# A change to a kernel

A Trainium2 kernel in raw Bass for eight cores. Each change is traced through the code before it is run; then its result is given, and at the end why.

## The inputs

The reference program's inputs, by name, type and shape, before any split over the cores:

~~~text
L0_attn_x: float32 [4, 4096, 1024]
L0_attn_wq: float32 [1024, 1024]
L0_attn_wk: float32 [256, 1024]
L0_attn_wv: float32 [256, 1024]
L0_attn_wo: float32 [1024, 1024]
L0_attn_q_norm_w: float32 [64]
L0_attn_k_norm_w: float32 [64]
L0_ffn_W_r: float32 [1024, 1024]
L0_ffn_W_k: float32 [1024, 1024]
L0_ffn_W_v: float32 [1024, 1024]
L0_ffn_mu_r: float32 [1024]
L0_ffn_mu_k: float32 [1024]
~~~

## The kernel

This version passes the check below. Parts that the changes do not touch are left out, as marked.

~~~python
import numpy as np
import concourse.bass as bass
import concourse.mybir as mybir
from concourse.bass_utils import run_bass_kernel_spmd
F32 = mybir.dt.float32
AF = mybir.ActivationFunctionType
ALU = mybir.AluOpType
D = 1024
NCH = 8
NH = 16
HD = 64
B, L = 4, 4096
CORE_T = 2048
HALO = 16
TILE = 512
NT = CORE_T // TILE
TT = TILE + HALO
BLOCKS = [(0, 112), (112, 112), (224, 112), (336, 112), (448, 64)]
NSTEP = 2 * len(BLOCKS)
NU = 11
NLOAD = 22
NEG = -1e30
SHIFT = 8.0
# ... lines 24 to 45 left out
QA11, QA12, QA22, QS3, QS1, QS2, QS4 = range(7)
KQ, QM, QL, F0, F1, R0, R1, O0, O1, W0, W1 = range(NU)
XN, XK, XR, AT, KA = range(5)
PROD = [XN, XN, XN, XK, XK, XR, XR, AT, AT, KA, KA]
LOADS = [[0, 1], [2, 3], [4], [6, 7], [8, 9], [10, 11], [12, 13], [14, 15], [16, 17], [18, 19], [20, 21]]
VLOAD = 5
def build_program():
    nc = bass.Bass("TRN2", target_bir_lowering=False, dynamic_dma_scratch_size=1024)
    xin = nc.dram_tensor("xin", [D, CORE_T + HALO], F32, kind="ExternalInput").ap()
    yout = nc.dram_tensor("yout", [D, CORE_T], F32, kind="ExternalOutput").ap()
    w_all = nc.dram_tensor("w_all", [NLOAD * 128, 2048], F32, kind="ExternalInput").ap()
    c_mask = nc.dram_tensor("c_mask", [128, 1792], F32, kind="ExternalInput").ap()
    c_blk = nc.dram_tensor("c_blk", [128, 128], F32, kind="ExternalInput").ap()
    c_selq = nc.dram_tensor("c_selq", [128, 64], F32, kind="ExternalInput").ap()
    c_selqt = nc.dram_tensor("c_selqt", [128, 256], F32, kind="ExternalInput").ap()
    c_vec = nc.dram_tensor("c_vec", [128, 32], F32, kind="ExternalInput").ap()
    sb = lambda name, shape: nc.alloc_sbuf_tensor(name, shape, F32).ap()
    pm = lambda name, shape: nc.alloc_psum_tensor(name, shape, F32).ap()
# ... lines 64 to 68 left out
    tbufs = [sb("tbuf0", [128, 4096]), sb("tbuf1", [128, 4096])]
    wslots = [sb("wslot0", [128, 3584]), sb("wslot1", [128, 3584]),
              sb("wslot2", [128, 3584]), sb("wslot3", [128, 3584])]
    p1bufs = [sb("p1buf0", [128, 512]), sb("p1buf1", [128, 512])]
    u2buf = sb("u2buf", [128, 512])
    u3buf = sb("u3buf", [128, 512])
    kbuf = sb("kbuf", [128, 2 * TT])
    vbuf = sb("vbuf", [128, 5 * 256])
    pbuf = sb("pbuf", [128, 2 * 1024])
    rden = sb("rden", [128, 448])
    ksq = sb("ksq", [128, 2 * TILE])
# ... lines 80 to 91 left out
    onesd = sb("onesd", [128, 128])
# ... lines 93 to 96 left out
    psD = [pm("psD0", [128, 512]), pm("psD1", [128, 512]), pm("psD2", [128, 512]), pm("psD3", [128, 512])]
    SCALE, EPS_LN, EPS_RMS, ZERO, FIRST = (vec[:, i:i + 1] for i in range(5))
    QNW, KNW = vec[:, 5:6], vec[:, 6:7]
    MUR = [vec[:, 8 + i:9 + i] for i in range(NCH)]
    MUK = [vec[:, 16 + i:17 + i] for i in range(NCH)]
    v3 = lambda ap, n: ap.rearrange("p (c t) -> p c t", t=n)
# ... lines 103 to 106 left out
    RAW = {XN: xn3[:, :, HALO:TT], XK: xkr3, XR: xry3, AT: qbuf3, KA: kact3}
    def tparts(tt, prod):
        t4 = tbufs[(5 * tt + prod) % 2].rearrange("p (k c t) -> p k c t", k=4, c=4)
        t3 = t4[:, 2] if prod == XN else RAW[prod][:, 0:4, 256:512]
        return t4[:, 0], t4[:, 1], t3, t4[:, 3]
    sqparts = [kact, tbufs[1]]
    def quarter(j, row, col):
        tok = slice(256 * col, 256 * col + 256)
        if j == KQ:
            ktok = slice(HALO + 256 * col, HALO + 256 * col + 256)
            return [(0, 256, kbuf3[:, row:row + 1, ktok]), (256, 512, qbuf3[:, 4 * row:4 * row + 1, tok])]
        if j == QM:
            return [(0, 512, qbuf3[:, 4 * row + 1:4 * row + 3, tok])]
        if j == QL:
            return [(0, 256, qbuf3[:, 4 * row + 3:4 * row + 4, tok])]
        if j in (F0, F1):
            return [(0, 512, kact3[:, 4 * row + 2 * (j - F0):4 * row + 2 * (j - F0) + 2, tok])]
        if j in (R0, R1):
            return [(0, 512, xkr3[:, 4 * row + 2 * (j - R0):4 * row + 2 * (j - R0) + 2, tok])]
        return [(0, 512, ct3[:, 2 * row:2 * row + 2, tok])]
    width = lambda j: 256 * len(LOADS[j])
    sem = lambda name: nc.semaphore(name).__enter__()
# ... lines 129 to 132 left out
    s_s12, s_s34 = sem("s12"), sem("s34")
    s_free = [sem("free%d" % i) for i in range(4)]
    s_p1, s_p6, s_p2, s_p7, s_p4, s_p3 = (sem(n) for n in ("p1", "p6", "p2", "p7", "p4", "p3"))
    s_p1c, s_u2, s_u3, s_c22, s_c11 = (sem(n) for n in ("p1c", "u2", "u3", "c22", "c11"))
    s_t = sem("tparts")
    s_xsq, s_sums, s_stat = sem("xsq"), sem("sums"), sem("stat")
    s_msq, s_var, s_std, s_xn = sem("msq"), sem("var"), sem("std"), sem("xn")
    s_lnsq, s_lnadd = sem("lnsq"), sem("lnadd")
    s_ksq, s_kss, s_kstd, s_kn = sem("ksq"), sem("kss"), sem("kstd"), sem("kn")
# ... lines 142 to 148 left out
    PARTS = [(0, HALO + 256), (HALO + 256, 256)]
    PART_PS = [(psS[:, 0:HALO + 256], psS[:, 512:768 + HALO]), (psN[:, 0:256], psO[:, 0:256])]
    order = []
    for tt in range(NT):
# ... lines 153 to 156 left out
    BANK = {job: (i % 4, i // 4) for i, job in enumerate(order)}
    def sync_program(e):
        def load_w(tt, pos):
            n = NLOAD * tt + pos
            dst = wslots[n % 4][:, 0:2048]
            e.dma_start(out=dst, in_=w_all[128 * pos:128 * pos + 128, :]).then_inc(s_w[n % 4], 16)
        xin3 = xin.rearrange("(c p) t -> p c t", p=128)
        yout3 = yout.rearrange("(c p) t -> p c t", p=128)
        for h, (lo, n) in enumerate(PARTS):
# ... lines 166 to 179 left out
        for tt in range(NT):
# ... lines 181 to 232 left out
    def tensor_program(e):
        def bank(job):
            b, n = BANK[job]
            if n > 0:
                e.wait_ge(s_free[b], n)
            return psD[b]
        def product(tt, j, group, quad, rhs, first):
            ps = psD[BANK[group, tt, j][0]]
            for i, pos in enumerate(LOADS[j]):
                slot = wslots[(NLOAD * tt + pos) % 4]
                for c in range(4):
                    mm = e.matmul(ps[:, 256 * i:256 * i + 256],
                                  slot[:, 512 * quad + 128 * c:512 * quad + 128 * c + 128], rhs[:, c, :],
                                  start=(first and i == 0 and c == 0), stop=(c == 3), skip_group_check=True)
            return mm
        def front(tt, j):
            prod = PROD[j]
            bank(("G1", tt, j))
            if tt == 0 and j == KQ:
                e.wait_ge(s_wa, 32)
            else:
                for pos in LOADS[j]:
                    n = NLOAD * tt + pos
                    e.wait_ge(s_w[n % 4], 16 * (n // 4 + 1))
            if j == KQ:
                e.wait_ge(s_xn, 2 * tt + 1)
            elif j == F0:
                e.wait_ge(s_xk, tt + 1)
            elif j == R0:
                e.wait_ge(s_xr, tt + 1)
            elif j == O0:
                e.wait_ge(s_att, NSTEP * tt + NSTEP)
            elif j == W0:
                e.wait_ge(s_kact, 4 * tt + 4)
            product(tt, j, "G1", QA11, RAW[prod][:, 0:4, 0:256], True).then_inc(s_p1, 1)
        def weighed(tt, j):
            return (NLOAD - 1) * tt + LOADS[j][-1] + (1 if j <= QL else 0)
        def p6(tt, j):
            t = 4 * (5 * tt + PROD[j])
            bank(("G2", tt, j))
            e.wait_ge(s_s12, weighed(tt, j))
            e.wait_ge(s_t, t + 2)
            product(tt, j, "G2", QS2, tparts(tt, PROD[j])[1], True).then_inc(s_p6, 1)
        def p5(tt, j):
            bank(("G3", tt, j))
            product(tt, j, "G3", QS1, tparts(tt, PROD[j])[0], True)
        def p2(tt, j):
            if j == KQ:
                e.wait_ge(s_xn, 2 * tt + 2)
            e.wait_ge(s_p1c, NU * tt + j + 1)
            product(tt, j, "G1", QA12, RAW[PROD[j]][:, 4:8, 0:256], False).then_inc(s_p2, 1)
        def p7(tt, j):
            e.wait_ge(s_u2, NU * tt + j + 1)
            e.wait_ge(s_t, 4 * (5 * tt + PROD[j]) + 3)
            e.wait_ge(s_s34, weighed(tt, j))
            product(tt, j, "G2", QS3, tparts(tt, PROD[j])[2], False).then_inc(s_p7, 1)
        def p4(tt, j):
            e.wait_ge(s_u3, NU * tt + j + 1)
            e.wait_ge(s_t, 4 * (5 * tt + PROD[j]) + 4)
            product(tt, j, "G2", QA22, tparts(tt, PROD[j])[3], False).then_inc(s_p4, 1)
        def p3(tt, j):
            e.wait_ge(s_c22, NU * tt + j + 1)
            product(tt, j, "G3", QS4, RAW[PROD[j]][:, 4:8, 256:512], False).then_inc(s_p3, 1)
        def values_mm(tt, g):
            qoff, qlen = BLOCKS[g]
            ps = bank(("V", tt, g))
            n = NLOAD * tt + VLOAD
            wv = wslots[n % 4]
            if g == 0:
                e.wait_ge(s_w[n % 4], 16 * (n // 4 + 1))
            for ci in range(NCH):
                mm = e.matmul(ps[0:qlen + HALO, 0:256], xnc(ci, qoff, qlen + HALO),
                              wv[:, 256 * ci:256 * ci + 256], start=(ci == 0), stop=(ci == NCH - 1))
            mm.then_inc(s_vmm, 1)
        def scores(tt, st):
            qoff, qlen = BLOCKS[st // 2]
            kw, pair = qlen + HALO, st % 2
            if st == 0:
                e.wait_ge(s_qn, 8 * tt + 8)
                e.wait_ge(s_kn, tt + 1)
            if tt + st > 0:
                e.wait_ge(s_mask, NSTEP * tt + st)
            for par in range(2):
                q4 = qbuf3[64 * par:64 * par + 64, pair:8:2, qoff:qoff + qlen]
                mm = e.matmul(psS[0:kw, 512 * par:512 * par + 4 * qlen],
                              kbuf[64 * par:64 * par + 64, TT * pair + qoff:TT * pair + qoff + kw],
                              q4, start=True, stop=True)
            mm.then_inc(s_s, 1)
        def weigh(tt, st):
            qoff, qlen = BLOCKS[st // 2]
            kw, pair = qlen + HALO, st % 2
            e.wait_ge(s_exp, NSTEP * tt + st + 1)
            if st == 0:
                e.wait_ge(s_v, tt + 1)
            if tt + st > 0:
                e.wait_ge(s_att, NSTEP * tt + st)
            for par in range(2):
                p4 = pbuf[0:kw, 1024 * (st % 2) + 448 * par:1024 * (st % 2) + 448 * par + 4 * qlen]
                e.matmul(psN[64 * par:64 * par + 64, 0:4 * qlen],
                         vbuf[0:kw, 256 * (st // 2) + 128 * pair + 64 * par:256 * (st // 2) + 128 * pair + 64 * par + 64],
                         p4, start=True, stop=True)
            for par in range(2):
                p4 = pbuf[0:kw, 1024 * (st % 2) + 448 * par:1024 * (st % 2) + 448 * par + 4 * qlen]
                mm = e.matmul(psO[64 * par:64 * par + 64, 0:4 * qlen], ones64[0:kw, :],
                              p4, start=True, stop=True)
            mm.then_inc(s_pv, 1)
        def attend(tt, st):
            if st + 1 < NSTEP:
                scores(tt, st + 1)
            weigh(tt, st)
        e.wait_ge(s_init, 1)
        for h, (lo, n) in enumerate(PARTS):
            for ci in range(NCH):
                e.wait_ge(s_xsq, NCH * h + ci + 1)
                e.matmul(PART_PS[h][1], onesd[:, :], sqparts[h][:, n * ci:n * ci + n],
# ... lines 348 to 351 left out
        for tt in range(NT):
# ... lines 353 to 363 left out
                        mm = e.matmul(psO[:, 0:HALO], slot[:, 512 * quad + 128 * c:512 * quad + 128 * c + 128],
                                      rhs[:, c, :], start=(i == 0 and c == 0), stop=(i == 1 and c == 3))
                mm.then_inc(s_kh, 1)
            p6(tt, KQ)
            p5(tt, KQ)
            if tt > 0:
                p2(tt, KQ)
            p7(tt, KQ)
            front(tt, QM)
            p4(tt, KQ)
            p3(tt, KQ)
            if tt == 0:
                e.wait_ge(s_const, 64)
            p6(tt, QM)
            p5(tt, QM)
            for ko in range(2):
                e.wait_ge(s_ksq, tt + 1)
                e.matmul(psS[:, 512 * ko:512 * ko + 512], blk[:, :], ch(ksq, ko),
# ... lines 382 to 387 left out
            front(tt, QL)
            p4(tt, QM)
            p3(tt, QM)
            p6(tt, QL)
            p5(tt, QL)
            p2(tt, QL)
            p7(tt, QL)
            values_mm(tt, 0)
# ... lines 396 to 414 left out
            for i in range(4):
                ps = [psS[:, 0:512], psS[:, 512:1024], psN[:, :], psO[:, :]][i]
                e.matmul(ps, selqt[32 * i:32 * i + 32, 128:256], qstd[32 * i:32 * i + 32, :],
                         start=True, stop=True).then_inc(s_bco, 1)
            front(tt, F0)
            p6(tt, F0)
            scores(tt, 0)
            p5(tt, F0)
            p2(tt, F0)
            attend(tt, 0)
            p7(tt, F0)
            front(tt, F1)
            attend(tt, 1)
            p4(tt, F0)
            p3(tt, F0)
            attend(tt, 2)
            p6(tt, F1)
            p5(tt, F1)
            attend(tt, 3)
            p2(tt, F1)
            p7(tt, F1)
            attend(tt, 4)
            front(tt, R0)
            p4(tt, F1)
            attend(tt, 5)
            p3(tt, F1)
            p6(tt, R0)
            attend(tt, 6)
            p5(tt, R0)
            p2(tt, R0)
            attend(tt, 7)
            p7(tt, R0)
            front(tt, R1)
            attend(tt, 8)
            p4(tt, R0)
            p3(tt, R0)
            attend(tt, 9)
            p6(tt, R1)
            p5(tt, R1)
            p2(tt, R1)
            p7(tt, R1)
            front(tt, O0)
            p4(tt, R1)
            p3(tt, R1)
            p6(tt, O0)
            p5(tt, O0)
            p2(tt, O0)
            p7(tt, O0)
            front(tt, O1)
# ... lines 464 to 467 left out
            p4(tt, O0)
            p3(tt, O0)
            for j in (O1, W0, W1):
                p6(tt, j)
                p5(tt, j)
                p2(tt, j)
                p7(tt, j)
                if j != W1:
# ... lines 476 to 480 left out
    def vector_program(e):
        def bcast(row, n):
            return row.unsqueeze(1).broadcast_to([128, n, row.shape[1]])
        def u2(tt, j):
            w, n = width(j), NU * tt + j
            e.drain()
            e.wait_ge(s_p6, n + 1)
            e.wait_ge(s_p1c, n + 1)
            e.tensor_tensor(u2buf[:, 0:w], psD[BANK["G2", tt, j][0]][:, 0:w], p1bufs[n % 2][:, 0:w],
                            op=ALU.add).then_inc(s_u2, 1)
        def u3(tt, j):
            w, n = width(j), NU * tt + j
            e.drain()
            e.wait_ge(s_p7, n + 1)
            e.tensor_tensor(u3buf[:, 0:w], psD[BANK["G2", tt, j][0]][:, 0:w], p1bufs[n % 2][:, 0:w],
                            op=ALU.add).then_inc(s_u3, 1)
            e.drain()
            for lo, hi, dst in quarter(j, 1, 1):
                op = e.tensor_tensor(dst, v3(psD[BANK["G3", tt, j][0]][:, lo:hi], 256), v3(u3buf[:, lo:hi], 256),
                                     op=ALU.add)
            op.then_inc(s_c22, 1)
        def c21(tt, j):
            n, b = NU * tt + j, BANK["G2", tt, j][0]
            e.wait_ge(s_p4, n + 1)
            for lo, hi, dst in quarter(j, 1, 0):
                op = e.tensor_tensor(dst, v3(psD[b][:, lo:hi], 256), v3(p1bufs[n % 2][:, lo:hi], 256), op=ALU.add)
            op.then_inc(s_free[b], 1)
        def c12(tt, j):
            n, b = NU * tt + j, BANK["G3", tt, j][0]
            e.wait_ge(s_p3, n + 1)
            for lo, hi, dst in quarter(j, 0, 1):
                op = e.tensor_tensor(dst, v3(psD[b][:, lo:hi], 256), v3(u2buf[:, lo:hi], 256), op=ALU.add)
            op.then_inc(s_free[b], 1)
        def t12(tt, prod):
            raw, (t1, t2, _, _) = RAW[prod], tparts(tt, prod)
            e.tensor_tensor(t1, raw[:, 0:4, 256:512], raw[:, 0:4, 0:256], op=ALU.subtract).then_inc(s_t, 1)
            e.drain()
            e.tensor_tensor(t2, raw[:, 4:8, 256:512], t1, op=ALU.subtract).then_inc(s_t, 1)
        def t3(tt, prod):
            raw = RAW[prod]
            e.tensor_tensor(tparts(tt, prod)[2], raw[:, 4:8, 256:512], raw[:, 0:4, 256:512],
                            op=ALU.subtract).then_inc(s_t, 1)
        def t4(tt, prod):
            _, t2, _, t4_ = tparts(tt, prod)
            e.drain()
            e.tensor_tensor(t4_, RAW[prod][:, 4:8, 0:256], t2, op=ALU.subtract).then_inc(s_t, 1)
        def shift_diff(c):
            e.tensor_tensor(xry3[:, c:c + 2, :], xn3[:, c:c + 2, HALO:TT], xn3[:, c:c + 2, HALO - 1:TT - 1],
                            op=ALU.subtract)
        def mix(dst, mu, ci):
            return e.scalar_tensor_tensor(ch(dst, ci), ch(xry, ci), mu[ci], xnc(ci, HALO - 1, TILE),
                                          op0=ALU.mult, op1=ALU.add)
        def k_reciprocal(i):
            e.reciprocal(ksq[:, 256 * i:256 * i + 256], ksq[:, 256 * i:256 * i + 256])
        def v_copy(tt, g):
            b, n = BANK["V", tt, g]
            kw = BLOCKS[g][1] + HALO
            e.wait_ge(s_vmm, 5 * tt + g + 1)
            e.tensor_copy(vbuf[0:kw, 256 * g:256 * g + 256], psD[b][0:kw, 0:256]).then_inc(s_free[b], 1)
        def add_mask(tt, st):
            qlen = BLOCKS[st // 2][1]
            kw, pair = qlen + HALO, st % 2
            e.wait_ge(s_s, NSTEP * tt + st + 1)
            if NSTEP * tt + st >= 2:
                e.wait_ge(s_pv, NSTEP * tt + st - 1)
            if st < 2 and tt > 0:
                e.wait_ge(s_post, 10 * tt)
            for par in range(2):
                sc = v3(psS[0:kw, 512 * par:512 * par + 4 * qlen], qlen)
                mk = v3(mask[0:kw, 896 * pair + 448 * par:896 * pair + 448 * par + 448], 112)[:, :, 0:qlen]
                pb = v3(pbuf[0:kw, 1024 * (st % 2) + 448 * par:1024 * (st % 2) + 448 * par + 4 * qlen], qlen)
                op = e.scalar_tensor_tensor(pb, sc, SCALE[0:kw, :], mk, op0=ALU.mult, op1=ALU.add)
            op.then_inc(s_mask, 1)
        def normalise(tt, st):
            qoff, qlen = BLOCKS[st // 2]
            e.wait_ge(s_pv, NSTEP * tt + st + 1)
            e.reciprocal(rden[:, 0:4 * qlen], psO[:, 0:4 * qlen])
            e.drain()
            e.tensor_tensor(qbuf3[:, st % 2:8:2, qoff:qoff + qlen], v3(psN[:, 0:4 * qlen], qlen),
                            v3(rden[:, 0:4 * qlen], qlen), op=ALU.mult).then_inc(s_att, 1)
        def post_o(tt, j):
            if j == O0:
                e.wait_ge(s_xres, 16 * (tt + 1))
            e.drain()
            for row in range(2):
                y = xry3[:, 4 * row + 2 * (j - O0):4 * row + 2 * (j - O0) + 2, :]
                e.tensor_tensor(y, y, ct3[:, 2 * row:2 * row + 2, :], op=ALU.add).then_inc(s_post, 1)
        def post_w(tt, j, row, lo, hi):
            e.wait_ge(s_r, 4 * tt + 4)
            e.wait_ge(s_c11, 4 * tt + 2 + j - W0 + 1)
            e.drain()
            st = slice(4 * row + 2 * (j - W0), 4 * row + 2 * (j - W0) + 2)
            c = ct3[:, 2 * row:2 * row + 2, lo:hi]
            e.tensor_tensor(c, c, xkr3[:, st, lo:hi], op=ALU.mult)
            e.drain()
            e.tensor_tensor(xry3[:, st, lo:hi], xry3[:, st, lo:hi], c, op=ALU.add).then_inc(s_post, 1)
        def sums_x(i):
            x3, s3 = xn3[:, :, HALO:TT], v3(ksq, TILE)
            if i == 0:
                e.tensor_tensor(s3, x3[:, 0:2, :], x3[:, 2:4, :], op=ALU.add)
            elif i < 3:
                e.drain()
                e.tensor_tensor(s3, s3, x3[:, 2 + 2 * i:4 + 2 * i, :], op=ALU.add)
            else:
                e.drain()
                e.tensor_tensor(sumx[:, HALO:TT], ch(ksq, 0), ch(ksq, 1), op=ALU.add)
        def ln_variance(n, ps, lo, hi):
            e.wait_ge(s_msq, n)
            e.scalar_tensor_tensor(lnb[:, lo:hi], ps, EPS_LN, lna[:, lo:hi],
                                   op0=ALU.add, op1=ALU.subtract).then_inc(s_var, 1)
        def ln_centre(c0, c1, ps, lo, hi):
            x = xn3[:, c0:c1, lo:hi]
            e.tensor_tensor(x, x, bcast(ps, c1 - c0), op=ALU.subtract)
        def ln_reciprocal(n, lo, hi):
            e.wait_ge(s_std, n)
            e.reciprocal(lnb[:, lo:hi], lna[:, lo:hi])
        def ln_scale(c0, c1, lo, hi):
            x = xn3[:, c0:c1, lo:hi]
            return e.tensor_tensor(x, x, bcast(lnb[:, lo:hi], c1 - c0), op=ALU.mult)
# ... lines 600 to 619 left out
        t3(0, XN)
        t4(0, XN)
        for tt in range(NT):
            u2(tt, KQ)
            u3(tt, KQ)
            if tt > 0:
                e.wait_ge(s_y, 96 * tt)
            shift_diff(0)
            shift_diff(2)
            c21(tt, KQ)
            shift_diff(4)
            e.drain()
            mix(xkr, MUK, 0)
            c12(tt, KQ)
            shift_diff(6)
            mix(xkr, MUK, 1)
            u2(tt, QM)
            e.drain()
            for ci in range(2, 6):
                mix(xkr, MUK, ci)
            u3(tt, QM)
            for ci in range(6, 8):
                op = mix(xkr, MUK, ci)
            op.then_inc(s_xk, 1)
            c21(tt, QM)
            e.wait_ge(s_kstd, tt + 1)
            k_reciprocal(0)
            c12(tt, QM)
            u2(tt, QL)
            u3(tt, QL)
            c21(tt, QL)
            c12(tt, QL)
            v_copy(tt, 0)
            k_reciprocal(1)
# ... lines 654 to 682 left out
                                       op0=ALU.mult, op1=ALU.mult).then_inc(s_qn, 1)
            t3(tt, XK)
            t4(tt, XK)
            u2(tt, F0)
            add_mask(tt, 0)
            mix(xry, MUR, 0)
            mix(xry, MUR, 1)
            add_mask(tt, 1)
            normalise(tt, 0)
            u3(tt, F0)
            add_mask(tt, 2)
            normalise(tt, 1)
            c21(tt, F0)
            mix(xry, MUR, 2)
            mix(xry, MUR, 3)
            c12(tt, F0)
            add_mask(tt, 3)
            normalise(tt, 2)
            u2(tt, F1)
            mix(xry, MUR, 4)
            mix(xry, MUR, 5)
            add_mask(tt, 4)
            normalise(tt, 3)
            mix(xry, MUR, 6)
            mix(xry, MUR, 7).then_inc(s_xr, 1)
            e.drain()
            e.tensor_copy(xn3[:, :, 0:HALO], xn3[:, :, TILE:TT]).then_inc(s_halo, 1)
            u3(tt, F1)
            add_mask(tt, 5)
            normalise(tt, 4)
            t12(tt, XR)
            c21(tt, F1)
            add_mask(tt, 6)
            normalise(tt, 5)
            t3(tt, XR)
            t4(tt, XR)
            c12(tt, F1)
            u2(tt, R0)
            add_mask(tt, 7)
            normalise(tt, 6)
            add_mask(tt, 8)
            normalise(tt, 7)
            u3(tt, R0)
            add_mask(tt, 9)
            normalise(tt, 8)
            c21(tt, R0)
            c12(tt, R0)
            normalise(tt, 9)
            u2(tt, R1)
            e.drain()
            t12(tt, AT)
            t3(tt, AT)
            u3(tt, R1)
            if tt + 1 < NT:
                e.wait_ge(s_x, 16 * (tt + 1))
                for i in range(4):
                    sums_x(i)
            else:
                t4(tt, AT)
            c21(tt, R1)
            if tt + 1 < NT:
                e.wait_ge(s_lnsq, 2 * tt + 1)
                e.drain()
# ... lines 746 to 749 left out
                e.tensor_tensor(pbuf[:, 0:1024], pbuf[:, 0:1024], pbuf[:, 1024:2048], op=ALU.add)
                e.drain()
                e.tensor_tensor(ksq[:, :], ksq[:, :], pbuf[:, 0:1024], op=ALU.add)
            u2(tt, O0)
            if tt + 1 < NT:
                e.tensor_tensor(sumsq[:, HALO:TT], ch(ksq, 0), ch(ksq, 1), op=ALU.add).then_inc(s_sums, 1)
                t4(tt, AT)
            e.wait_ge(s_kact, 4 * tt + 4)
            t12(tt, KA)
            u3(tt, O0)
            t3(tt, KA)
            c21(tt, O0)
            if tt + 1 < NT:
                ln_variance(tt + 3, psO[:, :], HALO, TT)
            t4(tt, KA)
            c12(tt, O0)
            e.wait_ge(s_c11, 4 * tt + 1)
            post_o(tt, O0)
            u2(tt, O1)
            if tt + 1 < NT:
                ln_centre(0, 4, psN[:, :], HALO, TT)
                ln_reciprocal(tt + 3, HALO, TT)
            u3(tt, O1)
            if tt + 1 < NT:
                ln_centre(4, 8, psN[:, :], HALO, TT)
            c21(tt, O1)
            c12(tt, O1)
            e.wait_ge(s_c11, 4 * tt + 2)
            post_o(tt, O1)
            u2(tt, W0)
            if tt + 1 < NT:
                e.drain()
                ln_scale(0, 4, HALO, TT).then_inc(s_xn, 1)
                ln_scale(4, 8, HALO, TT).then_inc(s_xn, 1)
            u3(tt, W0)
            for j in (W0, W1):
                if j == W1:
                    u2(tt, j)
                    if tt + 1 < NT:
                        t12(tt + 1, XN)
                        t3(tt + 1, XN)
                        t4(tt + 1, XN)
                    u3(tt, j)
                c21(tt, j)
                post_w(tt, j, 1, 0, 512)
                post_w(tt, j, 0, 0, 256)
                c12(tt, j)
                post_w(tt, j, 0, 256, 512)
    def scalar_program(e):
        def p1_copy(tt, j):
            w, n = width(j), NU * tt + j
            e.wait_ge(s_p1, n + 1)
            e.copy(p1bufs[n % 2][:, 0:w], psD[BANK["G1", tt, j][0]][:, 0:w]).then_inc(s_p1c, 1)
        def c11(tt, j):
            n, b = NU * tt + j, BANK["G1", tt, j][0]
            e.wait_ge(s_p2, n + 1)
            if j == O0 and tt + 1 < NT:
                e.wait_ge(s_sums, tt + 1)
            if j > O0:
                e.wait_ge(s_post, 10 * tt + (2, 4, 7)[j - O1])
            for lo, hi, dst in quarter(j, 0, 0):
                op = e.copy(dst, v3(psD[b][:, lo:hi], 256))
            op.then_inc(s_free[b], 1)
            if j >= O0:
                e.drain().then_inc(s_c11, 1)
        def finished(tt, j):
            b, n = BANK["G3", tt, j]
            e.wait_ge(s_free[b], n + 1)
            e.drain()
        def exps(tt, st):
            qlen = BLOCKS[st // 2][1]
            kw = qlen + HALO
            e.wait_ge(s_mask, NSTEP * tt + st + 1)
            pb = v3(pbuf[0:kw, 1024 * (st % 2):1024 * (st % 2) + 896], 448)[:, :, 0:4 * qlen]
            bias = FIRST if tt == 0 and st < 2 else ZERO
            e.activation(pb, pb, AF.Exp, bias=bias[0:kw, :]).then_inc(s_exp, 1)
        def square_relu(tt, j):
            finished(tt, j)
            for row in range(2):
                k = kact3[:, 4 * row + 2 * (j - F0):4 * row + 2 * (j - F0) + 2, :]
                e.activation(k, k, AF.Relu)
                e.drain()
                e.activation(k, k, AF.Square).then_inc(s_kact, 1)
        def sigmoid(tt, j):
            finished(tt, j)
            for row in range(2):
                r = xkr3[:, 4 * row + 2 * (j - R0):4 * row + 2 * (j - R0) + 2, :]
                e.activation(r, r, AF.Sigmoid).then_inc(s_r, 1)
        def ln_square(n, ps, lo, hi):
            e.wait_ge(s_stat, n)
            e.activation(lna[:, lo:hi], ps, AF.Square).then_inc(s_msq, 1)
        def ln_std(n, lo, hi):
            e.wait_ge(s_var, n)
            e.activation(lna[:, lo:hi], lnb[:, lo:hi], AF.Sqrt).then_inc(s_std, 1)
        for h, (lo, n) in enumerate(PARTS):
# ... lines 845 to 853 left out
        e.wait_ge(s_vec, 16)
        p1_copy(0, KQ)
        for tt in range(NT):
            c11(tt, KQ)
            p1_copy(tt, QM)
            finished(tt, KQ)
            e.activation(v3(ksq, TILE), kbuf3[:, :, HALO:TT], AF.Square).then_inc(s_ksq, 1)
            if tt == 0:
                e.wait_ge(s_kh, 1)
# ... lines 863 to 865 left out
                    op = e.activation(khs[:, HALO * ko:HALO * ko + HALO], ps[:, 0:HALO], AF.Square)
                op.then_inc(s_khsq, 1)
            e.activation(kact3[:, 0:8:4, :], qbuf3[:, 0:8:4, :], AF.Square).then_inc(s_qsq, 1)
            c11(tt, QM)
            e.wait_ge(s_kss, 2 * tt + 2)
            e.activation(ksq[:, :], psS[:, :], AF.Sqrt, bias=EPS_RMS).then_inc(s_kstd, 1)
            if tt == 0:
                e.wait_ge(s_khss, 1)
                e.activation(khs[:, :], psN[:, 0:2 * HALO], AF.Sqrt, bias=EPS_RMS).then_inc(s_khstd, 1)
            p1_copy(tt, QL)
            finished(tt, QM)
            for row in range(2):
                st = slice(4 * row + 1, 4 * row + 3)
                op = e.activation(kact3[:, st, :], qbuf3[:, st, :], AF.Square)
            op.then_inc(s_qsq, 1)
            c11(tt, QL)
            finished(tt, QL)
            e.activation(kact3[:, 3:8:4, :], qbuf3[:, 3:8:4, :], AF.Square).then_inc(s_qsq, 1)
            e.wait_ge(s_qss, tt + 1)
            e.activation(qstd[:, :], psN[:, :], AF.Sqrt, bias=EPS_RMS).then_inc(s_qstd, 1)
            p1_copy(tt, F0)
            exps(tt, 0)
            c11(tt, F0)
            exps(tt, 1)
            p1_copy(tt, F1)
            exps(tt, 2)
            exps(tt, 3)
            square_relu(tt, F0)
            exps(tt, 4)
            c11(tt, F1)
            exps(tt, 5)
            p1_copy(tt, R0)
            exps(tt, 6)
            square_relu(tt, F1)
            exps(tt, 7)
            c11(tt, R0)
            exps(tt, 8)
            p1_copy(tt, R1)
            exps(tt, 9)
            sigmoid(tt, R0)
            if tt + 1 < NT:
                e.wait_ge(s_s, NSTEP * tt + NSTEP)
                e.copy(kbuf3[:, :, 0:HALO], kbuf3[:, :, TILE:TT])
                e.wait_ge(s_x, 16 * (tt + 1))
                e.wait_ge(s_pv, NSTEP * tt + NSTEP)
                e.activation(v3(pbuf, TILE), xn3[:, 0:4, HALO:TT], AF.Square).then_inc(s_lnsq, 1)
            c11(tt, R1)
            p1_copy(tt, O0)
            if tt + 1 < NT:
                e.wait_ge(s_lnadd, tt + 1)
                e.activation(v3(pbuf, TILE), xn3[:, 4:8, HALO:TT], AF.Square).then_inc(s_lnsq, 1)
            sigmoid(tt, R1)
            c11(tt, O0)
            p1_copy(tt, O1)
            if tt + 1 < NT:
                ln_square(tt + 3, psN[:, :], HALO, TT)
                ln_std(tt + 3, HALO, TT)
            c11(tt, O1)
            p1_copy(tt, W0)
            c11(tt, W0)
            p1_copy(tt, W1)
            c11(tt, W1)
            if tt + 1 < NT:
                p1_copy(tt + 1, KQ)
    def gpsimd_program(e):
        def weight_sums(n, first, second):
            a11, a12, a22, a21, s1, s2, s4 = (wslots[n % 4][:, 512 * i:512 * i + 512] for i in range(7))
            if first:
                e.tensor_tensor(s1, a21, a22, op=ALU.add)
                e.drain()
                e.tensor_tensor(s2, s1, a11, op=ALU.subtract).then_inc(s_s12, 1)
            if second:
                e.tensor_tensor(a21, a11, a21, op=ALU.subtract)
                e.drain()
                e.tensor_tensor(s4, a12, s2, op=ALU.subtract).then_inc(s_s34, 1)
        for h, (lo, n) in enumerate(PARTS):
            for ci in range(1, NCH):
                if ci == 1:
                    e.wait_ge(s_x0[h][0], 16)
                e.wait_ge(s_x0[h][ci], 16)
                e.drain()
                op = e.tensor_tensor(sumx[:, lo:lo + n], xnc(0, lo, n) if ci == 1 else sumx[:, lo:lo + n],
                                     xnc(ci, lo, n), op=ALU.add)
            op.then_inc(s_sumx, 1)
        e.wait_ge(s_wa, 32)
        for n in range(2):
            e.wait_ge(s_w[n], 16)
            weight_sums(n, True, False)
        for n in range(2):
            weight_sums(n, False, True)
        for tt in range(NT):
            for pos in range(2 if tt == 0 else 0, NLOAD):
                if pos == VLOAD:
                    continue
                n = NLOAD * tt + pos
                e.wait_ge(s_w[n % 4], 16 * (n // 4 + 1))
                weight_sums(n, True, True)
# ... lines 963 to 969 left out
_NC_CACHE = [None]
def kernel(L0_attn_x, L0_attn_wq, L0_attn_wk, L0_attn_wv, L0_attn_wo,
# ... lines 972 to 974 left out
    def units(w, half):
        w = np.asarray(w, dtype=np.float32)
        out = []
        for u in range(half // 128):
            quads = [w[r * half + 128 * u:r * half + 128 * u + 128, 512 * c:512 * c + 512]
                     for r, c in ((0, 0), (0, 1), (1, 1), (1, 0))]
            q = np.stack([a.T.reshape(4, 128, 128) for a in quads])
            out.append(q.transpose(2, 0, 1, 3).reshape(128, 2048))
        return out
# ... lines 984 to 989 left out
    for c in range(8):
# ... lines 991 to 1001 left out
        vec[:, 5] = np.tile(np.asarray(L0_attn_q_norm_w, dtype=np.float32), 2)
        vec[:, 6] = np.tile(np.asarray(L0_attn_k_norm_w, dtype=np.float32), 2)
# ... lines 1004 to 1020 left out
~~~

## The check

Each version is built for the chip and then run in the instruction-level simulator with its race detector on. The run must end, and the outputs must be finite and agree with the reference within bounds. A version can fail by a data race, a semaphore race, a deadlock, NaN or inf, wrong values, a read of memory that it has not written, or a refusal by the build. The simulator fills memory that was never written with NaN and refuses most reads of bytes that still belong to an earlier tile. The race detector takes semaphore waits and drains, with what follows from them, as order. Queue order serves between TensorE's matmuls and transposes, except in the row-tile case below; on another engine it does not order a compute instruction's write after an earlier compute instruction's read, whatever the distance. It also counts as data races, when nothing orders them, two engines on one PSUM bank and 32-partition quadrant, reads included; two matmuls from different row tiles of one tiling mode into one bank and quadrant; and two Pool instructions in which different Q7 cores both read or both write the same 16 partitions, the cores being counted from each operand's start partition. A wait on an engine's compute instruction covers its earlier compute instructions. Most reads of SBUF or PSUM bytes last written under another tensor's name are refused, padding included.

## Change 1, to the kernel above

~~~diff
--- before.py
+++ after.py
@@ -69,9 +69,8 @@
     tbufs = [sb("tbuf0", [128, 4096]), sb("tbuf1", [128, 4096])]
     wslots = [sb("wslot0", [128, 3584]), sb("wslot1", [128, 3584]),
               sb("wslot2", [128, 3584]), sb("wslot3", [128, 3584])]
-    p1bufs = [sb("p1buf0", [128, 512]), sb("p1buf1", [128, 512])]
-    u2buf = sb("u2buf", [128, 512])
-    u3buf = sb("u3buf", [128, 512])
+    u2bufs = [sb("u2buf0", [128, 512]), sb("u2buf1", [128, 512])]
+    p5bufs = [sb("p5buf0", [128, 512]), sb("p5buf1", [128, 512])]
     kbuf = sb("kbuf", [128, 2 * TT])
     vbuf = sb("vbuf", [128, 5 * 256])
     pbuf = sb("pbuf", [128, 2 * 1024])
@@ -133,7 +132,8 @@
     s_s12, s_s34 = sem("s12"), sem("s34")
     s_free = [sem("free%d" % i) for i in range(4)]
     s_p1, s_p6, s_p2, s_p7, s_p4, s_p3 = (sem(n) for n in ("p1", "p6", "p2", "p7", "p4", "p3"))
-    s_p1c, s_u2, s_u3, s_c22, s_c11 = (sem(n) for n in ("p1c", "u2", "u3", "c22", "c11"))
+    s_p1c, s_p5, s_p5c = sem("p1c"), sem("p5"), sem("p5c")
+    s_u2, s_c22, s_c11, s_c21 = sem("u2"), sem("c22"), sem("c11"), sem("c21")
     s_t = sem("tparts")
     s_xsq, s_sums, s_stat = sem("xsq"), sem("sums"), sem("stat")
     s_msq, s_var, s_std, s_xn = sem("msq"), sem("var"), sem("std"), sem("xn")
@@ -267,15 +267,15 @@
             product(tt, j, "G1", QA11, RAW[prod][:, 0:4, 0:256], True).then_inc(s_p1, 1)
         def weighed(tt, j):
             return (NLOAD - 1) * tt + LOADS[j][-1] + (1 if j <= QL else 0)
-        def p6(tt, j):
-            t = 4 * (5 * tt + PROD[j])
-            bank(("G2", tt, j))
-            e.wait_ge(s_s12, weighed(tt, j))
-            e.wait_ge(s_t, t + 2)
-            product(tt, j, "G2", QS2, tparts(tt, PROD[j])[1], True).then_inc(s_p6, 1)
         def p5(tt, j):
             bank(("G3", tt, j))
-            product(tt, j, "G3", QS1, tparts(tt, PROD[j])[0], True)
+            e.wait_ge(s_s12, weighed(tt, j))
+            e.wait_ge(s_t, 4 * (5 * tt + PROD[j]) + 1)
+            product(tt, j, "G3", QS1, tparts(tt, PROD[j])[0], True).then_inc(s_p5, 1)
+        def p6(tt, j):
+            e.wait_ge(s_p1c, NU * tt + j + 1)
+            e.wait_ge(s_t, 4 * (5 * tt + PROD[j]) + 2)
+            product(tt, j, "G2", QS2, tparts(tt, PROD[j])[1], False).then_inc(s_p6, 1)
         def p2(tt, j):
             if j == KQ:
                 e.wait_ge(s_xn, 2 * tt + 2)
@@ -287,11 +287,11 @@
             e.wait_ge(s_s34, weighed(tt, j))
             product(tt, j, "G2", QS3, tparts(tt, PROD[j])[2], False).then_inc(s_p7, 1)
         def p4(tt, j):
-            e.wait_ge(s_u3, NU * tt + j + 1)
+            e.wait_ge(s_c22, NU * tt + j + 1)
             e.wait_ge(s_t, 4 * (5 * tt + PROD[j]) + 4)
             product(tt, j, "G2", QA22, tparts(tt, PROD[j])[3], False).then_inc(s_p4, 1)
         def p3(tt, j):
-            e.wait_ge(s_c22, NU * tt + j + 1)
+            e.wait_ge(s_p5c, NU * tt + j + 1)
             product(tt, j, "G3", QS4, RAW[PROD[j]][:, 4:8, 256:512], False).then_inc(s_p3, 1)
         def values_mm(tt, g):
             qoff, qlen = BLOCKS[g]
@@ -341,6 +341,9 @@
                 scores(tt, st + 1)
             weigh(tt, st)
         e.wait_ge(s_init, 1)
+        for i in range(4):
+            e.matmul(psD[BANK["G2", 0, KQ][0]][:, 128 * i:128 * i + 128], onesd[:, :], onesd[:, :],
+                     start=(i == 0), stop=(i == 3), skip_group_check=True)
         for h, (lo, n) in enumerate(PARTS):
             for ci in range(NCH):
                 e.wait_ge(s_xsq, NCH * h + ci + 1)
@@ -364,8 +367,8 @@
                         mm = e.matmul(psO[:, 0:HALO], slot[:, 512 * quad + 128 * c:512 * quad + 128 * c + 128],
                                       rhs[:, c, :], start=(i == 0 and c == 0), stop=(i == 1 and c == 3))
                 mm.then_inc(s_kh, 1)
+            p5(tt, KQ)
             p6(tt, KQ)
-            p5(tt, KQ)
             if tt > 0:
                 p2(tt, KQ)
             p7(tt, KQ)
@@ -374,8 +377,8 @@
             p3(tt, KQ)
             if tt == 0:
                 e.wait_ge(s_const, 64)
+            p5(tt, QM)
             p6(tt, QM)
-            p5(tt, QM)
             for ko in range(2):
                 e.wait_ge(s_ksq, tt + 1)
                 e.matmul(psS[:, 512 * ko:512 * ko + 512], blk[:, :], ch(ksq, ko),
@@ -388,8 +391,8 @@
             front(tt, QL)
             p4(tt, QM)
             p3(tt, QM)
+            p5(tt, QL)
             p6(tt, QL)
-            p5(tt, QL)
             p2(tt, QL)
             p7(tt, QL)
             values_mm(tt, 0)
@@ -417,9 +420,9 @@
                 e.matmul(ps, selqt[32 * i:32 * i + 32, 128:256], qstd[32 * i:32 * i + 32, :],
                          start=True, stop=True).then_inc(s_bco, 1)
             front(tt, F0)
+            p5(tt, F0)
+            scores(tt, 0)
             p6(tt, F0)
-            scores(tt, 0)
-            p5(tt, F0)
             p2(tt, F0)
             attend(tt, 0)
             p7(tt, F0)
@@ -428,8 +431,8 @@
             p4(tt, F0)
             p3(tt, F0)
             attend(tt, 2)
+            p5(tt, F1)
             p6(tt, F1)
-            p5(tt, F1)
             attend(tt, 3)
             p2(tt, F1)
             p7(tt, F1)
@@ -438,9 +441,9 @@
             p4(tt, F1)
             attend(tt, 5)
             p3(tt, F1)
+            p5(tt, R0)
+            attend(tt, 6)
             p6(tt, R0)
-            attend(tt, 6)
-            p5(tt, R0)
             p2(tt, R0)
             attend(tt, 7)
             p7(tt, R0)
@@ -449,15 +452,15 @@
             p4(tt, R0)
             p3(tt, R0)
             attend(tt, 9)
+            p5(tt, R1)
             p6(tt, R1)
-            p5(tt, R1)
             p2(tt, R1)
             p7(tt, R1)
             front(tt, O0)
             p4(tt, R1)
             p3(tt, R1)
+            p5(tt, O0)
             p6(tt, O0)
-            p5(tt, O0)
             p2(tt, O0)
             p7(tt, O0)
             front(tt, O1)
@@ -468,8 +471,8 @@
             p4(tt, O0)
             p3(tt, O0)
             for j in (O1, W0, W1):
+                p5(tt, j)
                 p6(tt, j)
-                p5(tt, j)
                 p2(tt, j)
                 p7(tt, j)
                 if j != W1:
@@ -481,35 +484,18 @@
     def vector_program(e):
         def bcast(row, n):
             return row.unsqueeze(1).broadcast_to([128, n, row.shape[1]])
-        def u2(tt, j):
-            w, n = width(j), NU * tt + j
-            e.drain()
-            e.wait_ge(s_p6, n + 1)
-            e.wait_ge(s_p1c, n + 1)
-            e.tensor_tensor(u2buf[:, 0:w], psD[BANK["G2", tt, j][0]][:, 0:w], p1bufs[n % 2][:, 0:w],
-                            op=ALU.add).then_inc(s_u2, 1)
-        def u3(tt, j):
-            w, n = width(j), NU * tt + j
-            e.drain()
+        def c22(tt, j):
+            n, b = NU * tt + j, BANK["G2", tt, j][0]
             e.wait_ge(s_p7, n + 1)
-            e.tensor_tensor(u3buf[:, 0:w], psD[BANK["G2", tt, j][0]][:, 0:w], p1bufs[n % 2][:, 0:w],
-                            op=ALU.add).then_inc(s_u3, 1)
-            e.drain()
+            e.wait_ge(s_p5c, n + 1)
             for lo, hi, dst in quarter(j, 1, 1):
-                op = e.tensor_tensor(dst, v3(psD[BANK["G3", tt, j][0]][:, lo:hi], 256), v3(u3buf[:, lo:hi], 256),
-                                     op=ALU.add)
+                op = e.tensor_tensor(dst, v3(psD[b][:, lo:hi], 256), v3(p5bufs[n % 2][:, lo:hi], 256), op=ALU.add)
             op.then_inc(s_c22, 1)
-        def c21(tt, j):
-            n, b = NU * tt + j, BANK["G2", tt, j][0]
-            e.wait_ge(s_p4, n + 1)
-            for lo, hi, dst in quarter(j, 1, 0):
-                op = e.tensor_tensor(dst, v3(psD[b][:, lo:hi], 256), v3(p1bufs[n % 2][:, lo:hi], 256), op=ALU.add)
-            op.then_inc(s_free[b], 1)
         def c12(tt, j):
             n, b = NU * tt + j, BANK["G3", tt, j][0]
             e.wait_ge(s_p3, n + 1)
             for lo, hi, dst in quarter(j, 0, 1):
-                op = e.tensor_tensor(dst, v3(psD[b][:, lo:hi], 256), v3(u2buf[:, lo:hi], 256), op=ALU.add)
+                op = e.tensor_tensor(dst, v3(psD[b][:, lo:hi], 256), v3(u2bufs[n % 2][:, lo:hi], 256), op=ALU.add)
             op.then_inc(s_free[b], 1)
         def t12(tt, prod):
             raw, (t1, t2, _, _) = RAW[prod], tparts(tt, prod)
@@ -567,7 +553,7 @@
                 e.tensor_tensor(y, y, ct3[:, 2 * row:2 * row + 2, :], op=ALU.add).then_inc(s_post, 1)
         def post_w(tt, j, row, lo, hi):
             e.wait_ge(s_r, 4 * tt + 4)
-            e.wait_ge(s_c11, 4 * tt + 2 + j - W0 + 1)
+            e.wait_ge(s_c11 if row == 0 else s_c21, 4 * tt + 2 + j - W0 + 1)
             e.drain()
             st = slice(4 * row + 2 * (j - W0), 4 * row + 2 * (j - W0) + 2)
             c = ct3[:, 2 * row:2 * row + 2, lo:hi]
@@ -620,34 +606,28 @@
         t3(0, XN)
         t4(0, XN)
         for tt in range(NT):
-            u2(tt, KQ)
-            u3(tt, KQ)
+            c22(tt, KQ)
             if tt > 0:
                 e.wait_ge(s_y, 96 * tt)
             shift_diff(0)
             shift_diff(2)
-            c21(tt, KQ)
             shift_diff(4)
             e.drain()
             mix(xkr, MUK, 0)
             c12(tt, KQ)
             shift_diff(6)
             mix(xkr, MUK, 1)
-            u2(tt, QM)
             e.drain()
             for ci in range(2, 6):
                 mix(xkr, MUK, ci)
-            u3(tt, QM)
+            c22(tt, QM)
             for ci in range(6, 8):
                 op = mix(xkr, MUK, ci)
             op.then_inc(s_xk, 1)
-            c21(tt, QM)
             e.wait_ge(s_kstd, tt + 1)
             k_reciprocal(0)
             c12(tt, QM)
-            u2(tt, QL)
-            u3(tt, QL)
-            c21(tt, QL)
+            c22(tt, QL)
             c12(tt, QL)
             v_copy(tt, 0)
             k_reciprocal(1)
@@ -683,22 +663,19 @@
                                        op0=ALU.mult, op1=ALU.mult).then_inc(s_qn, 1)
             t3(tt, XK)
             t4(tt, XK)
-            u2(tt, F0)
             add_mask(tt, 0)
             mix(xry, MUR, 0)
             mix(xry, MUR, 1)
             add_mask(tt, 1)
             normalise(tt, 0)
-            u3(tt, F0)
+            c22(tt, F0)
             add_mask(tt, 2)
             normalise(tt, 1)
-            c21(tt, F0)
             mix(xry, MUR, 2)
             mix(xry, MUR, 3)
             c12(tt, F0)
             add_mask(tt, 3)
             normalise(tt, 2)
-            u2(tt, F1)
             mix(xry, MUR, 4)
             mix(xry, MUR, 5)
             add_mask(tt, 4)
@@ -707,39 +684,34 @@
             mix(xry, MUR, 7).then_inc(s_xr, 1)
             e.drain()
             e.tensor_copy(xn3[:, :, 0:HALO], xn3[:, :, TILE:TT]).then_inc(s_halo, 1)
-            u3(tt, F1)
+            c22(tt, F1)
             add_mask(tt, 5)
             normalise(tt, 4)
             t12(tt, XR)
-            c21(tt, F1)
             add_mask(tt, 6)
             normalise(tt, 5)
             t3(tt, XR)
             t4(tt, XR)
             c12(tt, F1)
-            u2(tt, R0)
             add_mask(tt, 7)
             normalise(tt, 6)
             add_mask(tt, 8)
             normalise(tt, 7)
-            u3(tt, R0)
+            c22(tt, R0)
             add_mask(tt, 9)
             normalise(tt, 8)
-            c21(tt, R0)
             c12(tt, R0)
             normalise(tt, 9)
-            u2(tt, R1)
             e.drain()
             t12(tt, AT)
             t3(tt, AT)
-            u3(tt, R1)
+            c22(tt, R1)
             if tt + 1 < NT:
                 e.wait_ge(s_x, 16 * (tt + 1))
                 for i in range(4):
                     sums_x(i)
             else:
                 t4(tt, AT)
-            c21(tt, R1)
             if tt + 1 < NT:
                 e.wait_ge(s_lnsq, 2 * tt + 1)
                 e.drain()
@@ -750,59 +722,70 @@
                 e.tensor_tensor(pbuf[:, 0:1024], pbuf[:, 0:1024], pbuf[:, 1024:2048], op=ALU.add)
                 e.drain()
                 e.tensor_tensor(ksq[:, :], ksq[:, :], pbuf[:, 0:1024], op=ALU.add)
-            u2(tt, O0)
             if tt + 1 < NT:
                 e.tensor_tensor(sumsq[:, HALO:TT], ch(ksq, 0), ch(ksq, 1), op=ALU.add).then_inc(s_sums, 1)
                 t4(tt, AT)
             e.wait_ge(s_kact, 4 * tt + 4)
             t12(tt, KA)
-            u3(tt, O0)
+            c22(tt, O0)
             t3(tt, KA)
-            c21(tt, O0)
             if tt + 1 < NT:
                 ln_variance(tt + 3, psO[:, :], HALO, TT)
             t4(tt, KA)
             c12(tt, O0)
             e.wait_ge(s_c11, 4 * tt + 1)
+            e.wait_ge(s_c21, 4 * tt + 1)
             post_o(tt, O0)
-            u2(tt, O1)
             if tt + 1 < NT:
                 ln_centre(0, 4, psN[:, :], HALO, TT)
                 ln_reciprocal(tt + 3, HALO, TT)
-            u3(tt, O1)
+            c22(tt, O1)
             if tt + 1 < NT:
                 ln_centre(4, 8, psN[:, :], HALO, TT)
-            c21(tt, O1)
             c12(tt, O1)
             e.wait_ge(s_c11, 4 * tt + 2)
+            e.wait_ge(s_c21, 4 * tt + 2)
             post_o(tt, O1)
-            u2(tt, W0)
             if tt + 1 < NT:
                 e.drain()
                 ln_scale(0, 4, HALO, TT).then_inc(s_xn, 1)
                 ln_scale(4, 8, HALO, TT).then_inc(s_xn, 1)
-            u3(tt, W0)
+            c22(tt, W0)
             for j in (W0, W1):
                 if j == W1:
-                    u2(tt, j)
                     if tt + 1 < NT:
                         t12(tt + 1, XN)
                         t3(tt + 1, XN)
                         t4(tt + 1, XN)
-                    u3(tt, j)
-                c21(tt, j)
+                    c22(tt, j)
                 post_w(tt, j, 1, 0, 512)
                 post_w(tt, j, 0, 0, 256)
                 c12(tt, j)
                 post_w(tt, j, 0, 256, 512)
     def scalar_program(e):
         def p1_copy(tt, j):
+            w = width(j)
+            b, n = BANK["G2", tt, j]
+            e.wait_ge(s_p1, NU * tt + j + 1)
+            if n > 0:
+                e.wait_ge(s_free[b], n)
+            e.copy(psD[b][:, 0:w], psD[BANK["G1", tt, j][0]][:, 0:w]).then_inc(s_p1c, 1)
+        def p5_copy(tt, j):
             w, n = width(j), NU * tt + j
-            e.wait_ge(s_p1, n + 1)
-            e.copy(p1bufs[n % 2][:, 0:w], psD[BANK["G1", tt, j][0]][:, 0:w]).then_inc(s_p1c, 1)
+            e.wait_ge(s_p5, n + 1)
+            if n > 1:
+                e.wait_ge(s_c22, n - 1)
+            e.copy(p5bufs[n % 2][:, 0:w], psD[BANK["G3", tt, j][0]][:, 0:w]).then_inc(s_p5c, 1)
+        def u2(tt, j):
+            w, n = width(j), NU * tt + j
+            e.wait_ge(s_p6, n + 1)
+            if n > 1:
+                b, k = BANK["G3", (n - 2) // NU, (n - 2) % NU]
+                e.wait_ge(s_free[b], k + 1)
+            e.copy(u2bufs[n % 2][:, 0:w], psD[BANK["G2", tt, j][0]][:, 0:w]).then_inc(s_u2, 1)
         def c11(tt, j):
-            n, b = NU * tt + j, BANK["G1", tt, j][0]
-            e.wait_ge(s_p2, n + 1)
+            b = BANK["G1", tt, j][0]
+            e.wait_ge(s_p2, NU * tt + j + 1)
             if j == O0 and tt + 1 < NT:
                 e.wait_ge(s_sums, tt + 1)
             if j > O0:
@@ -812,6 +795,14 @@
             op.then_inc(s_free[b], 1)
             if j >= O0:
                 e.drain().then_inc(s_c11, 1)
+        def c21(tt, j):
+            b = BANK["G2", tt, j][0]
+            e.wait_ge(s_p4, NU * tt + j + 1)
+            for lo, hi, dst in quarter(j, 1, 0):
+                op = e.copy(dst, v3(psD[b][:, lo:hi], 256))
+            op.then_inc(s_free[b], 1)
+            if j >= O0:
+                e.drain().then_inc(s_c21, 1)
         def finished(tt, j):
             b, n = BANK["G3", tt, j]
             e.wait_ge(s_free[b], n + 1)
@@ -854,8 +845,11 @@
         e.wait_ge(s_vec, 16)
         p1_copy(0, KQ)
         for tt in range(NT):
+            p5_copy(tt, KQ)
+            u2(tt, KQ)
             c11(tt, KQ)
             p1_copy(tt, QM)
+            c21(tt, KQ)
             finished(tt, KQ)
             e.activation(v3(ksq, TILE), kbuf3[:, :, HALO:TT], AF.Square).then_inc(s_ksq, 1)
             if tt == 0:
@@ -866,6 +860,8 @@
                     op = e.activation(khs[:, HALO * ko:HALO * ko + HALO], ps[:, 0:HALO], AF.Square)
                 op.then_inc(s_khsq, 1)
             e.activation(kact3[:, 0:8:4, :], qbuf3[:, 0:8:4, :], AF.Square).then_inc(s_qsq, 1)
+            p5_copy(tt, QM)
+            u2(tt, QM)
             c11(tt, QM)
             e.wait_ge(s_kss, 2 * tt + 2)
             e.activation(ksq[:, :], psS[:, :], AF.Sqrt, bias=EPS_RMS).then_inc(s_kstd, 1)
@@ -873,35 +869,48 @@
                 e.wait_ge(s_khss, 1)
                 e.activation(khs[:, :], psN[:, 0:2 * HALO], AF.Sqrt, bias=EPS_RMS).then_inc(s_khstd, 1)
             p1_copy(tt, QL)
+            c21(tt, QM)
             finished(tt, QM)
             for row in range(2):
                 st = slice(4 * row + 1, 4 * row + 3)
                 op = e.activation(kact3[:, st, :], qbuf3[:, st, :], AF.Square)
             op.then_inc(s_qsq, 1)
+            p5_copy(tt, QL)
+            u2(tt, QL)
             c11(tt, QL)
+            c21(tt, QL)
             finished(tt, QL)
             e.activation(kact3[:, 3:8:4, :], qbuf3[:, 3:8:4, :], AF.Square).then_inc(s_qsq, 1)
             e.wait_ge(s_qss, tt + 1)
             e.activation(qstd[:, :], psN[:, :], AF.Sqrt, bias=EPS_RMS).then_inc(s_qstd, 1)
             p1_copy(tt, F0)
             exps(tt, 0)
+            p5_copy(tt, F0)
+            u2(tt, F0)
             c11(tt, F0)
             exps(tt, 1)
             p1_copy(tt, F1)
             exps(tt, 2)
+            c21(tt, F0)
             exps(tt, 3)
             square_relu(tt, F0)
+            p5_copy(tt, F1)
+            u2(tt, F1)
             exps(tt, 4)
             c11(tt, F1)
             exps(tt, 5)
             p1_copy(tt, R0)
+            c21(tt, F1)
             exps(tt, 6)
             square_relu(tt, F1)
             exps(tt, 7)
+            p5_copy(tt, R0)
+            u2(tt, R0)
             c11(tt, R0)
             exps(tt, 8)
             p1_copy(tt, R1)
             exps(tt, 9)
+            c21(tt, R0)
             sigmoid(tt, R0)
             if tt + 1 < NT:
                 e.wait_ge(s_s, NSTEP * tt + NSTEP)
@@ -909,24 +918,39 @@
                 e.wait_ge(s_x, 16 * (tt + 1))
                 e.wait_ge(s_pv, NSTEP * tt + NSTEP)
                 e.activation(v3(pbuf, TILE), xn3[:, 0:4, HALO:TT], AF.Square).then_inc(s_lnsq, 1)
+            p5_copy(tt, R1)
+            u2(tt, R1)
             c11(tt, R1)
             p1_copy(tt, O0)
+            c21(tt, R1)
             if tt + 1 < NT:
                 e.wait_ge(s_lnadd, tt + 1)
                 e.activation(v3(pbuf, TILE), xn3[:, 4:8, HALO:TT], AF.Square).then_inc(s_lnsq, 1)
             sigmoid(tt, R1)
+            p5_copy(tt, O0)
+            u2(tt, O0)
             c11(tt, O0)
             p1_copy(tt, O1)
+            c21(tt, O0)
             if tt + 1 < NT:
                 ln_square(tt + 3, psN[:, :], HALO, TT)
                 ln_std(tt + 3, HALO, TT)
+            p5_copy(tt, O1)
+            u2(tt, O1)
             c11(tt, O1)
             p1_copy(tt, W0)
+            c21(tt, O1)
+            p5_copy(tt, W0)
+            u2(tt, W0)
             c11(tt, W0)
             p1_copy(tt, W1)
+            c21(tt, W0)
+            p5_copy(tt, W1)
+            u2(tt, W1)
             c11(tt, W1)
             if tt + 1 < NT:
                 p1_copy(tt + 1, KQ)
+            c21(tt, W1)
     def gpsimd_program(e):
         def weight_sums(n, first, second):
             a11, a12, a22, a21, s1, s2, s4 = (wslots[n % 4][:, 512 * i:512 * i + 512] for i in range(7))
~~~

### Trace

1. The diff, hunk by hunk.
- Buffers: `p1bufs`, `u2buf`, `u3buf` (four of [128, 512]) become `u2bufs` and `p5bufs` (also four). SBUF use is unchanged.
- Semaphores: `s_u3` goes; `s_p5`, `s_p5c`, `s_c21` arrive.
- Tensor: `p5` claims the G3 bank and increments `s_p5`. `p6` no longer claims G2, waits `s_p1c` and accumulates with `first` False. `p4` waits `s_c22`, `p3` waits `s_p5c`.
- A dummy set of four matmuls fills the G2 bank of (0, KQ).
- The p5/p6 order is swapped throughout.
- Vector: `u2`, `u3`, `c21` go, with their drains; `c22` arrives without a drain. `post_w` and the `post_o` calls wait `s_c21`.
- Scalar: `p1_copy` writes the G2 bank from the G1 bank; `p5_copy`, `u2`, `c21` are added and called.

2. Arithmetic of the new chain. G2 holds P1 by copy, then P1+P6 (`u2`), then +P7 (`c22` adds P5), then +P4 (`c21`). G3 holds P5+P3, and `c12` adds U2. These match the old sums, provided that `p6` really adds to the copied data.

3. Bank handshakes within one job. `p1_copy` waits `s_p1`, and `p6` waits `s_p1c`. `u2` waits `s_p6`, and `p7` waits `s_u2`. `c22` waits `s_p7`, and `p4` waits `s_c22`. `c21` waits `s_p4`. On G3, `p5_copy` waits `s_p5`, `p3` waits `s_p5c`, `c12` waits `s_p3`. No two engines share a bank at once inside a job. The copy reads G1 while `p2` waits `s_p1c`. This closes.

4. SBUF rotation. `p5_copy` for job n=2 waits `s_c22 >= 1`, so job 0 has been read. `u2` for n=2 waits the release of job 0's G3 bank, done by `c12`, the last reader of `u2bufs[0]`. For n=43, the waits name job 41 in both. `c12` reads `u2bufs` after `s_p3`, and `p3` is behind `p7`, which waited `s_u2`. This closes.

5. Do the scalar streams deadlock in the attention stretch? Tensor: front F0, p5, scores 0, p6, p2, attend 0, p7. Scalar: p1_copy, exps 0, p5_copy, u2, c11, exps 1. `attend(tt, 0)` needs exp 0, which precedes the new copies; `p7` needs `u2`, which needs only `p6`. For F1, `p5`/`p6` follow attend 2, and `u2(F1)` follows exps 3 and `square_relu(F0)`, which waits `c12(F0)`; `p3(F0)` precedes attend 2. For R0, `p6` follows attend 6, while `u2(R0)` follows exps 7; scores 7 is issued in attend 6. No cycle appears here. The order at the end of a tile is partly left out and is not judged.

6. Written bits. Does `p6` accumulate on every column? Per the Trainium skill's PSUM page, ScalarE writes do not touch the bits, a `start` matmul clears the whole bank on its quadrants, and a matmul without it overwrites where the bit is clear. The dummy covers the first G2 bank with 4×128 columns. The lines that fill `order` are left out. If the order is KQ, QM, QL, then five V, then F0, F0's G2 is item 15, bank 3, whose last user is V2, item 11. `values_mm` with g=2 writes 128 partitions of columns 0:256 with `start=(ci == 0)`, so columns 256:512 are left clear. `p6(F0)` with i=1 would overwrite P1 there. All V matmuls must precede `front(tt, F0)`, since no V call is printed between it and `attend(tt, 0)`, whose `weigh` waits `s_v`. So the fault is likely: finite wrong values, seen only when outputs are compared.

7. Removed drains, first place: O0. The removed `u2(tt, O0)` began with `e.drain()`. What stood around it? Before: `e.tensor_tensor(ksq[:, :], ksq[:, :], pbuf[:, 0:1024], op=ALU.add)`. After: `e.tensor_tensor(sumsq[:, HALO:TT], ch(ksq, 0), ch(ksq, 1), op=ALU.add).then_inc(s_sums, 1)`. Both are Vector instructions under `if tt + 1 < NT`, and the first writes all 1024 columns of `ksq` that the second reads. With `u2` gone, the two stand next to each other with neither drain nor wait between them.
The Trainium skill's VectorE page states that consecutive DVE instructions do not make a same-engine read-after-write safe, and that stale tails were measured. In tile 0 this is an unordered write and read of `ksq`. Neighbouring pairs in that same sequence keep their `e.drain()`, including the one just before the `ksq` add. Nothing else orders the pair: the add carries no increment. This is a data race.

8. Removed drains, second place: O1. `post_o(tt, O0)` reads `ct3[:, 2:4, :]`; the next writer on the Vector engine is `c22(tt, O1)`, whose `quarter(O1, 1, 1)` is `ct3[:, 2:4, 256:512]`. Formerly `u2(tt, O1)` drained first. Now between them stand only `ln_centre` and `ln_reciprocal`. Does a semaphore close it? `c22` waits `s_p7` and `s_p5c`. `p7(O1)` waits `s_u2`, and scalar `u2(O1)` is issued before `c11(O1)`, the printed wait on `s_post`. `ln_reciprocal` waits `s_std`, whose chain starts at `ln_variance`, before `post_o`. So a write after an earlier read is also unordered. In the last tile `c22(W0)` follows `post_o(O1)` with no drain either.

9. Remaining places. `c22(W0)` in the earlier tiles has `e.drain()` before `ln_scale`. `c22(W1)` is separated from the row 1 `post_w(W0)` reads by the drains of later `post_w` calls. `c21` and `c11` on ct3 follow the `s_post` waits on the same engine: `c21(O1)` comes after `c11(O1)`, which waited for 2. `t12(KA)` writes its buffer long after drained reads. `finished` still drains the scalar engine before squares. These hold.

10. Weighing. The `ksq` to `sumsq` pair is unordered on every schedule, in the first tile, and rests on printed lines alone. The `ct3` pair comes next and also needs no unseen line. The lost P1 for F0 would give wrong values, but only the output comparison would show it, later than the race detector. The forecast is a data race on the Vector engine, from drains that went away with `u2`.

Verdict before the run: it fails with a data race (chance of passing: 3 in 100).

### Result

The version failed with a data race.

~~~text
RaceCondition: Single-core race (core 0)
READ(ksq) without proper synchronization with prior op WRITE(ksq) which is DVE instruction #133, but this READ is only synchronized with DVE instructions through #132.
Prior Instruction I-4270 : DVE TensorTensor out=[dt.float32@ksq_set:[[1024, 128], [1, 1024]]] in=[dt.float32@ksq_set:[[1024, 128], [1, 1024]], dt.float32@pbuf_set:[[2048, 128], [1, 1024]]] op=AluOpType.add 
Current Instruction I-4271 : DVE TensorTensor out=[dt.float32@sumsq_set+16:[[528, 128], [1, 512]]] in=[dt.float32@ksq_set:[[1024, 128], [1, 512]], dt.float32@ksq_set+512:[[1024, 128], [1, 512]]] op=AluOpType.add  update:S[sums]++1
~~~

## Trying a fix

Step 7 found it: DVE instruction #133 (I-4270) writes `ksq`, and I-4271, the `sumsq` add, reads it ordered only through #132. A drain is owed there. Step 8's `ct3` writes in `c22` need one too, and step 6's likely unset columns need a matmul.

~~~diff
--- before.py
+++ after.py
@@ -304,4 +304,8 @@
                 mm = e.matmul(ps[0:qlen + HALO, 0:256], xnc(ci, qoff, qlen + HALO),
                               wv[:, 256 * ci:256 * ci + 256], start=(ci == 0), stop=(ci == NCH - 1))
+            b, k = BANK["V", tt, g]
+            if BANK["G2", tt, F0] == (b, k + 1):
+                mm = e.matmul(ps[:, 256:512], onesd[:, :], wv[:, 0:256],
+                              start=False, stop=True, skip_group_check=True)
             mm.then_inc(s_vmm, 1)
         def scores(tt, st):
@@ -487,4 +491,5 @@
         def c22(tt, j):
             n, b = NU * tt + j, BANK["G2", tt, j][0]
+            e.drain()
             e.wait_ge(s_p7, n + 1)
             e.wait_ge(s_p5c, n + 1)
@@ -723,4 +728,5 @@
                 e.drain()
                 e.tensor_tensor(ksq[:, :], ksq[:, :], pbuf[:, 0:1024], op=ALU.add)
+                e.drain()
             if tt + 1 < NT:
                 e.tensor_tensor(sumsq[:, HALO:TT], ch(ksq, 0), ch(ksq, 1), op=ALU.add).then_inc(s_sums, 1)
~~~

The drains order `ksq` before `sumsq` and the `post_o` reads before `c22` rewrites `ct3`. The added matmul sets the bits of columns 256:512 before `v_copy` releases the bank, so `p6(F0)` adds to P1. It changes no semaphore count and no space. The left-out `order` lines and later tiles, which the first run never reached, are the remaining risk; the printed waits show no cycle. Chance of passing: 82 in 100.

The patched version passed the check.

The pass confirms that the patch cures the `ksq` race; it was not run on a chip. The `ct3` drain was not tested alone. In `c22` it runs for all eleven jobs of a tile, while the trace found a need for it only at `c22(tt, O1)` and at the last tile's `c22(tt, W0)`. The matmul guesses at the left-out `order` lines: "sets the bits" holds only if its condition does, so its need is unproven.

## Why change 1 failed

The stated check takes only waits and drains as order for a read after a write on the Vector engine; the Trainium skill's VectorE page likewise warns that a read directly behind the write it depends on, with no semaphore between them, can return stale data. Before the change, the drain that opened `u2(tt, O0)` protected the `sumsq` add.

Chip harm is unclear and not run. That page measured stale reads of a tail just written; here the reader meets the last column only at its last element.

The trace in hindsight. The forecast was right, and step 7 decided it.

Step 6's "So the fault is likely" rests on the left-out lines that fill `order` and is not borne out by any run: the first stopped at the race, and the patched version added a matmul whose condition depends on those same lines. From the printed lines alone, its pass cannot tell whether P1 was ever at risk.

Step 5 is inexact where it says of `u2` "which needs only `p6`": by the printed code `u2` also waits for the release of job n-2's G3 bank, and it stands behind `p5_copy` on the Scalar queue. For F0 both depend only on work issued earlier, so the finding of no cycle there stands.

Step 9's "long after drained reads" gives the wrong closer for TensorE's reads: `t12(tt, KA)` writes t1 and t2, which `p5` and `p6` of R1 read, and `c22(tt, R1)` closes them by waiting `s_p7`.

Step 9's sentence that `c21` and `c11` on ct3 follow the `s_post` waits is too wide: `c11(tt, O0)` waits for no `s_post` count. The previous tile's last `post_w` reads are closed for it by the Scalar waits on `s_mask` in `exps`, whose increments come after later drains on the Vector engine.

Step 8's `ct3` doubt is not tested by the message. By the printed lines it holds, and the drain in `c22` closes it in the patched version.

To carry over. When a Vector helper that begins with a drain is removed or moved to another engine, check at each old call site which dependent reads and writes on the Vector queue, adjacent or further apart, have lost the drain between them, and what still orders them.
